# A change to a kernel

A Trainium2 kernel in Tile. Each change is traced through the code before it is run; then its result is given, and at the end why.

## The inputs

From the reference program:

~~~python
kernel_name = 'mk_xattn_ffn_d2_seqx_r8_b64c0d'
~~~

The reference program's inputs, by name, type and shape:

~~~text
x: float32 [16, 128, 256]
fside_S2_0: float32 [128]
ctx_2048: float32 [16, 128, 256]
L0_xattn_k: float32 [16, 256]
L0_ffn_W: float32 [256, 256]
L0_ffn_bias: float32 [256]
L0_ffn_rw1: float32 [64, 256]
L0_ffn_rb1: float32 [64]
L0_ffn_rw2: float32 [32, 64]
L0_ffn_rb2: float32 [32]
L0_ffn_A: float32 [16, 16, 256]
L0_ffn_B: float32 [16, 256, 16]
L0_ffn_gates: float32 [16]
L1_xattn_wq: float32 [256, 256]
L1_xattn_bq: float32 [256]
L1_xattn_wkv: float32 [512, 256]
L1_xattn_bkv: float32 [512]
L1_xattn_wp: float32 [256, 256]
L1_xattn_bp: float32 [256]
L1_ffn_router_w: float32 [32, 256]
L1_ffn_expert_bias: float32 [32]
L1_ffn_gate_w: float32 [32, 128, 256]
L1_ffn_up_w: float32 [32, 128, 256]
L1_ffn_down_w: float32 [32, 256, 128]
L1_ffn_shared_gate_w: float32 [128, 256]
L1_ffn_shared_up_w: float32 [128, 256]
L1_ffn_shared_down_w: float32 [256, 128]
~~~

## The kernel

This version passes the check below.

~~~python
from contextlib import ExitStack
import concourse.bass as bass
import concourse.tile as tile
from concourse import mybir
from concourse.masks import make_identity
from concourse._compat import with_exitstack
F32 = mybir.dt.float32
U32 = mybir.dt.uint32
I32 = mybir.dt.int32
ET = mybir.EngineType
AF = mybir.ActivationFunctionType
ALU = mybir.AluOpType
AX = mybir.AxisListType
P = 128
B = 16
S = 128
D = 256
NC2 = D // P
NH = 8
NF = S // NH
G = 4
NG = B // G
GT = G * S
E0, R0 = 16, 16
RH = 64
HEADS, DH = 16, 16
HW = 32
E1, TOPK, HID = 32, 4, 128
T = B * S
NDYN = T * TOPK // P - 1
NBLK = E1 + NDYN
RB = T // P
NRB = E1 * RB + 1
ZB = 4
XW = D + 2
NO_ROW = 2 * T * TOPK
EPS = 1e-5
ROUND = 12582912.0
RSQRT_BITS = float(0x5F3759DF)
@with_exitstack
def kernel_body(
    ctx: ExitStack,
    tc: tile.TileContext,
    x,
    ctxT,
    kpad,
    skip,
    rw1T,
    rb1,
    rw2T,
    rb2,
    gates,
    AT,
    WT,
    BT,
    bias0,
    wq,
    bq,
    wkvT,
    bk,
    bv,
    wp,
    bp,
    rwT,
    ebias,
    moe_w,
    out,
):
    nc = tc.nc
    V, A, PE, GP = nc.vector, nc.scalar, nc.tensor, nc.gpsimd
    keep = ctx.enter_context(tc.tile_pool(name="keep", bufs=1))
    psum = {}
    def open_psum(name, **banks):
        if psum:
            psum.pop("pool").__exit__(None, None, None)
        pool = tc.tile_pool(name=name, bufs=1, space=bass.MemoryType.PSUM, reuse_waits="tile")
        psum.update(pool=pool, tiles=pool.__enter__(), banks=banks)
    def bank(tag, name):
        return psum["tiles"].tile([P, 512], F32, tag=tag, name=name, bufs=psum["banks"][tag])
    def ps_a(name):
        return bank("a", name)
    def ps_b(name):
        return bank("b", name)
    def ps_c(name):
        return bank("c", name)
    open_psum("ps_conv", a=4, b=2, c=2)
    flip = [0]
    def evacuate(dst, src):
        flip[0] ^= 1
        if flip[0]:
            V.tensor_copy(dst, src)
        else:
            A.copy(dst, src)
    ident = keep.tile([P, P], F32, name="ident")
    make_identity(nc, ident)
    flipped = keep.tile([P, P], F32, name="flipped")
    GP.memset(flipped, 0.0)
    GP.affine_select(
        out=flipped, in_=flipped, compare_op=ALU.not_equal, fill=1.0,
        base=1 - P, pattern=[[1, P]], channel_multiplier=1,
    )
    minus_round = keep.tile([P, 1], F32, name="minus_round")
    GP.memset(minus_round, -ROUND)
    iota_u = keep.tile([P, E1], U32, name="iota_u")
    GP.iota(iota_u, pattern=[[1, E1]], base=0, channel_multiplier=0)
    iota_f = keep.tile([P, E1], F32, name="iota_f")
    V.tensor_copy(iota_f, iota_u)
    tri = keep.tile([P, P], F32, name="tri")
    GP.memset(tri, 1.0)
    GP.affine_select(
        out=tri, in_=tri, compare_op=ALU.is_gt, fill=0.0,
        base=0, pattern=[[1, P]], channel_multiplier=-1,
    )
    ones = keep.tile([P, P], F32, name="ones")
    GP.memset(ones, 1.0)
    upto = keep.tile([E1, 2, E1], F32, name="upto")
    GP.memset(upto, 1.0)
    GP.affine_select(
        out=upto[:, 0, :], in_=upto[:, 0, :], compare_op=ALU.is_ge, fill=0.0,
        base=0, pattern=[[1, E1]], channel_multiplier=-1,
    )
    V.tensor_copy(upto[:, 1, :], ident[:E1, :E1])
    row0 = keep.tile([P, E1], F32, name="row0")
    V.tensor_scalar(row0, iota_f, float(T), None, ALU.mult)
    full = keep.tile([P, RB - 1], F32, name="full")
    V.tensor_scalar(full, iota_f[:, 1:RB], float(P), None, ALU.mult)
    part_u = keep.tile([P, 1], U32, name="part_u")
    GP.iota(part_u, pattern=[[0, 1]], base=0, channel_multiplier=1)
    part_f = keep.tile([P, 1], F32, name="part_f")
    V.tensor_copy(part_f, part_u)
    def layernorm_stats(src, n, pool, name):
        mv = pool.tile([P, n, 2], F32, tag="ln_mv", name=f"mv_{name}")
        for j in range(n):
            st = pool.tile([P, 6], F32, tag="ln_st", name=f"st_{name}_{j}", bufs=4)
            V.bn_stats(st, src[:, j, :])
            V.bn_aggr(mv[:, j, :], st)
        hv = pool.tile([P, n], F32, tag="ln_hv", name=f"hv_{name}")
        V.tensor_scalar(hv, mv[:, :, 1], EPS, None, ALU.add)
        rs = pool.tile([P, n], F32, tag="ln_rs", name=f"rs_{name}")
        V.tensor_scalar(rs.bitcast(I32), hv.bitcast(I32), -0.5, RSQRT_BITS, ALU.mult, ALU.add)
        V.tensor_scalar(hv, hv, -0.5, None, ALU.mult)
        nb = pool.tile([P, n], F32, tag="ln_nb", name=f"nb_{name}")
        for _ in range(3):
            V.tensor_tensor(nb, rs, rs, ALU.mult)
            V.tensor_tensor(nb, nb, hv, ALU.mult)
            V.scalar_tensor_tensor(rs, nb, 1.5, rs, ALU.add, ALU.mult)
        V.scalar_tensor_tensor(nb, mv[:, :, 0], -1.0, rs, ALU.mult, ALU.mult)
        return rs, nb
    def normalize(dst, src, n, rs, nb):
        for j in range(n):
            A.activation(
                dst[:, j, :], src[:, j, :], AF.Identity, bias=nb[:, j : j + 1], scale=rs[:, j : j + 1]
            )
    def layernorm(dst, src, n, pool, name):
        rs, nb = layernorm_stats(src, n, pool, name)
        normalize(dst, src, n, rs, nb)
    def transpose_two(dst, src, j0, name, copy=None):
        pt = ps_b(f"pt_{name}_{j0}")
        ptv = pt.rearrange("p (j c s) -> p j c s", j=2, c=NC2)
        for j in range(2):
            for c in range(NC2):
                PE.transpose(ptv[:, j, c, :], src[:, j0 + j, c * P : (c + 1) * P], ident)
        (copy or evacuate)(dst[:, :, j0 : j0 + 2, :].rearrange("p c j s -> p j c s"), ptv)
    def transpose_pair(dst, src, name):
        for j0 in range(0, src.shape[1], 2):
            transpose_two(dst, src, j0, name)
    def quantize(dst, src, n, pool, name):
        am = pool.tile([P, n], F32, tag="q_am", name=f"am_{name}")
        V.tensor_reduce(am, src, AX.X, ALU.max, apply_absolute_value=True)
        sc = pool.tile([P, n], F32, tag="q_sc", name=f"sc_{name}")
        V.tensor_scalar(sc, am, 1.0 / 127.0, 1e-8, ALU.mult, ALU.max)
        rs = pool.tile([P, n], F32, tag="q_rs", name=f"rsc_{name}")
        V.reciprocal(rs, sc)
        for j in range(n):
            V.tensor_scalar(dst[:, j, :], src[:, j, :], rs[:, j : j + 1], ROUND, ALU.mult, ALU.add)
        return sc
    def unquantize(dst, n, sc):
        for j in range(n):
            V.tensor_scalar(
                dst[:, j, :], dst[:, j, :], ROUND, sc[:, j : j + 1], ALU.subtract, ALU.mult
            )
    xs_dram = tc.dram_tile([NRB * P, XW], F32, name="xs_dram")
    ys_dram = tc.dram_tile([T * TOPK, D], F32, name="ys_dram")
    x1 = [keep.tile([P, G, D], F32, name=f"x1_{g}") for g in range(NG)]
    rows_i = keep.tile([P, B, TOPK], I32, name="rows_i")
    hit = keep.tile([P, B, E1], F32, name="hit")
    before = keep.tile([P, B + 1, E1], F32, name="before")
    V.memset(before[:, 0, :], 0.0)
    result_u = keep.tile([P, B, TOPK], U32, name="result_u")
    GP.iota(result_u, pattern=[[P * TOPK, B], [1, TOPK]], base=0, channel_multiplier=TOPK)
    mid_pool = tc.tile_pool(name="mid", bufs=1)
    mid = mid_pool.__enter__()
    kTs = [mid.tile([P, NC2, 2, GT], F32, name=f"kT_{i}") for i in range(2)]
    vas = [mid.tile([P, G, HEADS, HW], F32, name=f"va_{i}") for i in range(2)]
    cT = mid.tile([P, NC2, B, S], F32, name="cT")
    cTf = cT.rearrange("p c b s -> p c (b s)")
    wkv_sb = mid.tile([P, NC2, 2 * D], F32, name="wkv_sb")
    bv_bc = mid.tile([P, D], F32, name="bv_bc")
    with tc.tile_pool(name="conv", bufs=1) as cp:
        xs = []
        for g in range(NG):
            t = cp.tile([P, G, D], F32, name=f"xs_{g}")
            nc.sync.dma_start(t, x[g * G : (g + 1) * G].rearrange("b s d -> s b d"))
            xs.append(t)
        HB = B // 2
        for hf in range(2):
            cols = slice(hf * HB * S, (hf + 1) * HB * S)
            A.dma_start(cTf[:, :, cols], ctxT[:, cols].rearrange("(c p) t -> p c t", p=P))
        tt = cp.tile([P, NF, D], F32, name="tt")
        row = kpad.shape[1]
        for f in range(0, NF, 2):
            tr = cp.tile([P, 2, D], F32, tag="tr", name=f"tr_{f}", bufs=3)
            nc.sync.dma_start(tr, bass.AP(kpad.tensor, f * row, [[1, P], [row, 2], [1, D]]))
            pt = ps_c(f"ptt_{f}")
            PE.matmul(pt, flipped, tr.rearrange("p f l -> p (f l)"), start=True, stop=True)
            evacuate(tt[:, f : f + 2, :].rearrange("p f l -> p (f l)"), pt)
        skip_bc = cp.tile([P, S], F32, name="skip_bc")
        A.dma_start(skip_bc, skip.partition_broadcast(P))
        def load(src, shape, name, pool=keep, eng=None):
            t = pool.tile(shape, F32, name=name)
            (eng or nc.sync).dma_start(t, src)
            return t
        chunked = "(c p) o -> p c o"
        nc.sync.dma_start(wkv_sb, wkvT.rearrange(chunked, p=P))
        bk_sb = load(bk, [P, NC2], "bk_sb")
        nc.sync.dma_start(bv_bc, bv.partition_broadcast(P))
        rw1_sb = load(rw1T.rearrange(chunked, p=P), [P, NC2, RH], "rw1_sb")
        rb1_sb = load(rb1, [RH, 1], "rb1_sb")
        rw2_sb = load(rw2T, [RH, E0], "rw2_sb")
        rb2_bc = load(rb2.partition_broadcast(P), [P, E0], "rb2_bc")
        gates_bc = load(gates.partition_broadcast(P), [P, E0], "gates_bc")
        at_sb = load(AT.rearrange(chunked, p=P), [P, NC2, E0 * R0], "at_sb")
        wt_sb = load(WT.rearrange(chunked, p=P), [P, NC2, D], "wt_sb")
        bt_sb = load(BT.rearrange(chunked, p=P), [P, NC2, D], "bt_sb")
        bias0_bc = load(bias0.partition_broadcast(P), [P, D], "bias0_bc")
        bq_sb = load(bq, [P, NC2], "bq_sb")
        bp_bc = load(bp.partition_broadcast(P), [P, D], "bp_bc")
        rw_sb = load(rwT.rearrange(chunked, p=P), [P, NC2, E1], "rw_sb")
        eb_bc = load(ebias.partition_broadcast(P), [P, E1], "eb_bc")
        rbg = keep.tile([P, E0], F32, name="rbg")
        GP.tensor_tensor(rbg, rb2_bc, gates_bc, ALU.add)
        odd = cp.tile([P, 1], U32, name="odd")
        V.tensor_scalar(odd, part_u, DH, None, ALU.bitwise_and)
        kq = keep.tile([P, 2], F32, name="kq")
        V.tensor_scalar(kq[:, 1:2], odd, 0.25 / DH, None, ALU.mult)
        V.tensor_scalar(kq[:, 0:1], kq[:, 1:2], -1.0, 0.25, ALU.mult, ALU.add)
        bkq = keep.tile([P, NC2, 2], F32, name="bkq")
        for i in range(2):
            V.tensor_scalar(bkq[:, :, i], bk_sb, kq[:, i : i + 1], None, ALU.mult)
        zero = cp.tile([P, 2 * XW], F32, name="zero")
        GP.memset(zero, 0.0)
        for e in range(E1):
            rows = xs_dram[e * T : e * T + ZB * P]
            nc.sync.dma_start(
                rows.rearrange("(m p n) d -> p m (n d)", p=P, n=2),
                zero.unsqueeze(1).to_broadcast([P, ZB // 2, 2 * XW]),
            )
        nc.sync.dma_start(xs_dram[E1 * T :], zero[:, :XW])
        vT = cp.tile([P, NC2, B, S], F32, name="vT")
        for g in range(NG):
            xn = cp.tile([P, G, D], F32, tag="xn1", name=f"xn1_{g}", bufs=2)
            layernorm(xn, xs[g], G, cp, f"a{g}")
            transpose_pair(vT[:, :, g * G : (g + 1) * G, :], xn, f"v{g}")
        oT = cp.tile([P, NC2, B, S], F32, name="oT")
        cube = [P, HB, NH, NH]
        for hf in range(2):
            bs = slice(hf * HB, (hf + 1) * HB)
            for f in range(NF):
                ch = slice(f * NH, (f + 1) * NH)
                kv = []
                for c in range(NC2):
                    t = cp.tile([P, 512], F32, tag=f"kv{c}", name=f"kv{c}_{hf}_{f}", bufs=3)
                    GP.tensor_tensor(
                        t.rearrange("p (b j i) -> p b j i", b=HB, j=NH),
                        vT[:, c, bs, ch].unsqueeze(2).to_broadcast(cube),
                        cT[:, c, bs, ch].unsqueeze(3).to_broadcast(cube),
                        ALU.mult,
                    )
                    kv.append(t)
                y = [ps_a(f"y{c}_{hf}_{f}") for c in range(NC2)]
                PE.matmul(y[0], tt[:, f, 0:P], kv[0], start=True, stop=True)
                PE.matmul(y[1], tt[:, f, P:D], kv[0], start=True, stop=False)
                PE.matmul(y[1], tt[:, f, 0:P], kv[1], start=False, stop=True)
                for c in range(NC2):
                    pr = cp.tile([P, 512], F32, tag="pr", name=f"pr{c}_{hf}_{f}", bufs=3)
                    prv = pr.rearrange("p (b j i) -> p b j i", b=HB, j=NH)
                    V.tensor_tensor(
                        prv,
                        y[c].rearrange("p (b j i) -> p b j i", b=HB, j=NH),
                        cT[:, c, bs, ch].unsqueeze(2).to_broadcast(cube),
                        ALU.mult,
                    )
                    V.tensor_reduce(oT[:, c, bs, ch], prv, AX.X, ALU.add)
            for c in range(NC2):
                flat = [P, HB, S]
                t1 = cp.tile(flat, F32, tag="sk1", name=f"sk1_{hf}_{c}", bufs=1)
                GP.tensor_tensor(t1, vT[:, c, bs, :], cT[:, c, bs, :], ALU.mult)
                GP.tensor_tensor(t1, t1, skip_bc.unsqueeze(1).to_broadcast(flat), ALU.mult)
                sk = cp.tile([P, HB * NF], F32, tag="sk", name=f"sk_{hf}_{c}", bufs=2)
                V.tensor_reduce(
                    sk, t1.rearrange("p b (f i) -> p (b f) i", i=NH), AX.X, ALU.add
                )
                t2 = cp.tile([P, HB * NF, NH], F32, tag="sk2", name=f"sk2_{hf}_{c}", bufs=1)
                GP.tensor_tensor(
                    t2,
                    cT[:, c, bs, :].rearrange("p b (f j) -> p (b f) j", j=NH),
                    sk.unsqueeze(2).to_broadcast([P, HB * NF, NH]),
                    ALU.mult,
                )
                ov = oT[:, c, bs, :].rearrange("p b (f j) -> p (b f) j", j=NH)
                GP.tensor_tensor(ov, ov, t2, ALU.add)
            for b0 in range(hf * HB, (hf + 1) * HB, 2):
                po = ps_b(f"po_{b0}")
                pov = po.rearrange("p (j c l) -> p j c l", j=2, c=NC2)
                for j in range(2):
                    for c in range(NC2):
                        PE.transpose(pov[:, j, c, :], oT[:, c, b0 + j, :], ident)
                g, j0 = divmod(b0, G)
                V.tensor_tensor(
                    x1[g][:, j0 : j0 + 2, :],
                    xs[g][:, j0 : j0 + 2, :],
                    po.rearrange("p (j d) -> p j d", j=2),
                    ALU.add,
                )
    sync_dep = mybir.DependencyInfo(mybir.DependencyClass.Sync, mybir.DependencyReason.DATA)
    scatters, results = [], []
    def apart(ins, group, done):
        tc.declare_no_dep(ins, group=group, reason="disjoint rows")
        tc.add_to_no_dep_group(group, ins)
        done.append(ins)
    def after(ins, done):
        for d in done:
            tc.add_manual_dep(ins, d.name, sync_dep, reason="rows of all")
    at_pool = tc.tile_pool(name="at", bufs=2, reuse_waits="tile")
    gw = at_pool.__enter__()
    rt_pool = tc.tile_pool(name="rt", bufs=2, side="right", reuse_waits="tile")
    rt = rt_pool.__enter__()
    for t in vas:
        GP.memset(t, 0.0)
        GP.memset(t[:, :, :, DH : DH + 1], 1.0)
    wsh = rt.tile([P, moe_w.shape[2]], F32, name="wsh", bufs=1)
    nc.sync.dma_start(wsh, moe_w[E1])
    acc = x1
    open_psum("ps_groups", s=3, b=2, v=1, c=2)
    def onehot(dst, idx, n, name):
        V.tensor_tensor(
            dst,
            iota_f[:, :n].unsqueeze(1).to_broadcast([P, G, n]),
            idx.unsqueeze(2).to_broadcast([P, G, n]),
            ALU.is_equal,
        )
    def top8(src, name, pool):
        n = src.shape[1]
        mx = pool.tile([P, n, 8], F32, tag="mx", name=f"mx_{name}")
        ix = pool.tile([P, n, 8], U32, tag="ix", name=f"ix_{name}")
        for j in range(n):
            V.max(mx[:, j, :], src[:, j, :])
            V.max_index(ix[:, j, :], mx[:, j, :], src[:, j, :])
        ixf = pool.tile([P, n, 8], F32, tag="ixf", name=f"ixf_{name}")
        V.tensor_copy(ixf, ix)
        return mx, ixf
    wdT = {nm: keep.tile([P, NC2, NC2, P], F32, name=f"{nm}_dT") for nm in ("wq", "wp")}
    wqdT, wpdT = [wdT[nm].rearrange("p c o s -> p c (o s)") for nm in ("wq", "wp")]
    def quantized_weights():
        for i, (nm, src) in enumerate((("wq", wq), ("wp", wp))):
            w = rt.tile([P, NC2, D], F32, tag=f"gu{i}", name=f"{nm}_sb", bufs=1)
            nc.sync.dma_start(w, src.rearrange("(c p) o -> p c o", p=P))
            wd = rt.tile([P, NC2, D], F32, tag="pick", name=f"{nm}_d", bufs=1)
            yield
            sc = quantize(wd, w, NC2, gw, nm)
            yield
            unquantize(wd, NC2, sc)
            yield
            yield
            transpose_pair(wdT[nm], wd, nm)
            yield
    def keys_values(t4):
        cols = slice(t4 * GT, (t4 + 1) * GT)
        for o in range(NC2):
            pk = ps_c(f"pk_{t4}_{o}")
            for c in range(NC2):
                PE.matmul(
                    pk, wkv_sb[:, c, o * P : (o + 1) * P], cTf[:, c, cols],
                    start=(c == 0), stop=(c == NC2 - 1),
                )
            V.tensor_scalar(
                kTs[t4 % 2][:, o, 0, :], pk, kq[:, 0:1], bkq[:, o, 0:1], ALU.mult, ALU.add
            )
            A.activation(
                kTs[t4 % 2][:, o, 1, :], pk, AF.Identity, bias=bkq[:, o, 1:2], scale=kq[:, 1:2]
            )
            yield
        for b in range(t4 * G, (t4 + 1) * G):
            pv = ps_c(f"pv_{b}")
            for c in range(NC2):
                PE.matmul(
                    pv[:, :D], cT[:, c, b, :], wkv_sb[:, c, D : 2 * D],
                    start=(c == 0), stop=(c == NC2 - 1),
                )
            V.tensor_tensor(
                vas[t4 % 2][:, b % G, :, 0:DH],
                pv[:, :D].rearrange("p (h d) -> p h d", d=DH),
                bv_bc.rearrange("p (h d) -> p h d", d=DH),
                ALU.add,
            )
            yield
    def prepare(g):
        xn = gw.tile([P, G, D], F32, tag="xn", name=f"xn2_{g}")
        rs, nb = layernorm_stats(x1[g], G, gw, f"b{g}")
        yield
        normalize(xn, x1[g], G, rs, nb)
        GP.tensor_tensor(x1[g], x1[g], bias0_bc.unsqueeze(1).to_broadcast([P, G, D]), ALU.add)
        yield
        xT = gw.tile([P, NC2, G, S], F32, tag="xT", name=f"xT2_{g}")
        yield
        for j0 in range(0, G, 2):
            transpose_two(xT, xn, j0, f"f{g}", A.copy)
            yield
        xTf = xT.rearrange("p c j s -> p c (j s)")
        ph = ps_c(f"ph_{g}")
        for c in range(NC2):
            PE.matmul(ph[:RH, :], rw1_sb[:, c, :], xTf[:, c, :], start=(c == 0), stop=(c == NC2 - 1))
        hT = gw.tile([RH, GT], F32, tag="hT", name=f"hT_{g}")
        A.activation(hT, ph[:RH, :], AF.Silu, bias=rb1_sb)
        yield
        yield
        pl = ps_c(f"pl_{g}")
        plv = pl[:, : G * E0].rearrange("p (j e) -> p j e", j=G)
        for j in range(G):
            PE.matmul(plv[:, j, :], hT[:, j * S : (j + 1) * S], rw2_sb, start=True, stop=True)
        small = [P, G, E0]
        lg = gw.tile(small, F32, tag="lg0", name=f"lg0_{g}")
        V.tensor_tensor(lg, plv, rbg.unsqueeze(1).to_broadcast(small), ALU.add)
        yield
        mx, ixf = top8(lg, f"r{g}", gw)
        yield
        df = gw.tile([P, G], F32, tag="df", name=f"df_{g}")
        V.tensor_tensor(df, mx[:, :, 1], mx[:, :, 0], ALU.subtract)
        e2 = gw.tile([P, G], F32, tag="e2", name=f"e2_{g}")
        A.activation(e2, df, AF.Exp)
        yield
        c1 = gw.tile([P, G], F32, tag="c1", name=f"c1_{g}")
        V.tensor_scalar(c1, e2, 1.0, None, ALU.add)
        V.reciprocal(c1, c1)
        c2 = gw.tile([P, G], F32, tag="c2", name=f"c2_{g}")
        V.tensor_tensor(c2, e2, c1, ALU.mult)
        co = gw.tile(small, F32, tag="co", name=f"co_{g}")
        oh = gw.tile(small, F32, tag="oh0", name=f"oh0_{g}")
        onehot(co, ixf[:, :, 0], E0, "co")
        V.tensor_tensor(co, co, c1.unsqueeze(2).to_broadcast(small), ALU.mult)
        onehot(oh, ixf[:, :, 1], E0, "oh")
        V.tensor_tensor(oh, oh, c2.unsqueeze(2).to_broadcast(small), ALU.mult)
        V.tensor_tensor(co, co, oh, ALU.add)
        wxs = {}
        for j0 in range(0, G, 2):
            pa = ps_c(f"pa_{g}_{j0}")
            pav = pa.rearrange("p (j e r) -> p j e r", j=2, e=E0)
            for j in range(2):
                for c in range(NC2):
                    PE.matmul(
                        pa[:, j * D : (j + 1) * D], xT[:, c, j0 + j, :], at_sb[:, c, :],
                        start=(c == 0), stop=(c == NC2 - 1),
                    )
            wx = gw.tile([P, 2, E0, R0], F32, tag="wx", name=f"wx_{g}_{j0}")
            V.tensor_tensor(
                wx, pav, co[:, j0 : j0 + 2, :].unsqueeze(3).to_broadcast([P, 2, E0, R0]), ALU.mult
            )
            wxs[j0] = wx
            yield
        yield
        for j0 in range(0, G, 2):
            wxT = gw.tile([P, NC2, 2, S], F32, tag="wxT", name=f"wxT_{g}_{j0}")
            transpose_two(wxT, wxs[j0].rearrange("p j e r -> p j (e r)"), 0, f"w{g}_{j0}", A.copy)
            yield
            pf = ps_c(f"pf_{g}_{j0}")
            for j in range(2):
                o = pf[:, j * D : (j + 1) * D]
                for c in range(NC2):
                    PE.matmul(o, xT[:, c, j0 + j, :], wt_sb[:, c, :], start=(c == 0), stop=False)
                for c in range(NC2):
                    PE.matmul(o, wxT[:, c, j, :], bt_sb[:, c, :], start=False, stop=(c == NC2 - 1))
            V.tensor_tensor(
                x1[g][:, j0 : j0 + 2, :], x1[g][:, j0 : j0 + 2, :],
                pf.rearrange("p (j d) -> p j d", j=2), ALU.add,
            )
            yield
        xn = gw.tile([P, G, D], F32, tag="xn", name=f"xn3_{g}")
        rs, nb = layernorm_stats(x1[g], G, gw, f"c{g}")
        yield
        normalize(xn, x1[g], G, rs, nb)
        GP.tensor_tensor(x1[g], x1[g], bp_bc.unsqueeze(1).to_broadcast([P, G, D]), ALU.add)
        yield
        yield
        sc = quantize(xn, xn, G, gw, f"x{g}")
        yield
        unquantize(xn, G, sc)
        yield
        yield
        xT = gw.tile([P, NC2, G, S], F32, tag="xT", name=f"xT3_{g}")
        for j0 in range(0, G, 2):
            transpose_two(xT, xn, j0, f"q{g}", A.copy)
            yield
        yield
        qT = gw.tile([P, NC2, GT], F32, tag="qT", name=f"qT_{g}", bufs=3)
        for o in range(NC2):
            pq = ps_c(f"pq_{g}_{o}")
            for c in range(NC2):
                PE.matmul(
                    pq, wqdT[:, c, o * P : (o + 1) * P], xT[:, c].rearrange("p j s -> p (j s)"),
                    start=(c == 0), stop=(c == NC2 - 1),
                )
            A.activation(qT[:, o, :], pq, AF.Identity, bias=bq_sb[:, o : o + 1])
        ready[g] = qT
        yield
    ready = {}
    def attention():
        n_steps = 4 * B
        exs, pts, eTs, pvs, ods, scs = {}, {}, {}, {}, {}, {}
        ss = {}
        for n in range(n_steps + 8):
            if n < n_steps:
                b, r = divmod(n, 4)
                g, j = divmod(b, G)
                if r % 2 == 0:
                    seq = slice(j * S, (j + 1) * S)
                    for i in range(2):
                        ss[n + i] = bank("s", f"s_{n + i}")
                    for c in range(NC2):
                        for i in range(2):
                            rows = slice((r + i) * HW, (r + i + 1) * HW)
                            PE.matmul(
                                ss[n + i][:, c * 2 * S : (c + 1) * 2 * S].rearrange("p (h m) -> p h m", h=2),
                                ready[g][rows, c, seq], kTs[g % 2][rows, c, :, seq],
                                start=True, stop=True, tile_position=((r + i) * HW, 0),
                            )
                sc = ss.pop(n)
                scv = sc.rearrange("p (a m) -> p a m", a=4)
                nm = gw.tile([P, 4], F32, tag="nm", name=f"nm_{n}", bufs=4)
                V.tensor_reduce(nm, scv, AX.X, ALU.max)
                ex = gw.tile([P, 4, S], F32, tag="ex", name=f"ex_{n}", bufs=4)
                V.tensor_tensor(
                    ex, scv, nm.unsqueeze(2).to_broadcast([P, 4, S]), ALU.subtract
                )
                A.activation(ex, ex, AF.Exp)
                exs[n] = ex
            m = n - 2
            if 0 <= m < n_steps:
                ex = exs.pop(m)
                pt = ps_b(f"pe_{m}")
                for a in range(4):
                    PE.transpose(pt[:, a * S : (a + 1) * S], ex[:, a, :], ident)
                eT = gw.tile([P, 4, S], F32, tag="eT", name=f"eT_{m}", bufs=3)
                A.copy(eT.rearrange("p a n -> p (a n)"), pt)
                eTs[m] = eT
            m = n - 3
            if 0 <= m < n_steps:
                b, r = divmod(m, 4)
                if r == 0:
                    pvs[b] = bank("v", f"pav_{b}")
                eT = eTs.pop(m)
                g, j = divmod(b, G)
                for a in range(4):
                    PE.matmul(
                        pvs[b][a * HW : (a + 1) * HW, r * S : (r + 1) * S],
                        vas[g % 2][:, j, a // 2 * NH + r * 2 + a % 2, :], eT[:, a, :], start=True, stop=True,
                        tile_position=(0, a * HW),
                    )
                if r == 3:
                    oh = gw.tile([P, 4, S], F32, tag="oh", name=f"oh_{b}", bufs=1)
                    A.copy(oh.rearrange("p r n -> p (r n)"), pvs.pop(b))
                    ods[b] = oh
            m = n - 4
            if 0 <= m < n_steps and m % 4 == 3:
                b = m // 4
                oh = ods.pop(b)
                po = ps_c(f"po_{b}")
                for r in range(4):
                    PE.transpose(po[:, r * S : (r + 1) * S], oh[:, r, :], ident)
                pov = po.rearrange("p (h d) -> p h d", d=HW)
                rd = gw.tile([P, HEADS], F32, tag="rd", name=f"rd_{b}")
                V.reciprocal(rd, pov[:, :, DH])
                ob = gw.tile([P, 1, D], F32, tag="ob", name=f"ob_{b}")
                V.tensor_tensor(
                    ob.rearrange("p one (h d) -> p (one h) d", d=DH), pov[:, :, 0:DH],
                    rd.unsqueeze(2).to_broadcast([P, HEADS, DH]), ALU.mult,
                )
                ods[b] = gw.tile([P, 1, D], F32, tag="od", name=f"od_{b}")
                scs[b] = quantize(ods[b], ob, 1, gw, f"o{b}")
            m = n - 6
            if 0 <= m < n_steps and m % 4 == 3:
                b = m // 4
                od = ods.pop(b)
                pt = ps_b(f"pot_{b}")
                for c in range(NC2):
                    PE.transpose(pt[:, c * P : (c + 1) * P], od[:, 0, c * P : (c + 1) * P], ident)
                oTb = gw.tile([P, NC2, S], F32, tag="oTb", name=f"oTb_{b}")
                A.activation(
                    oTb.rearrange("p c n -> p (c n)"), pt[:, :D], AF.Identity, bias=minus_round
                )
                ods[b] = oTb
            m = n - 7
            if 0 <= m < n_steps and m % 4 == 3:
                b = m // 4
                g, j = divmod(b, G)
                oTb = ods.pop(b)
                pp = ps_c(f"pp_{b}")
                for c in range(NC2):
                    PE.matmul(
                        pp[:, :D], oTb[:, c, :], wpdT[:, c, :], start=(c == 0), stop=(c == NC2 - 1)
                    )
                V.scalar_tensor_tensor(
                    acc[g][:, j, :], pp[:, :D], scs.pop(b), acc[g][:, j, :], ALU.mult, ALU.add
                )
            yield
    xT4s = {}
    def route(b0, n):
        g, j0 = divmod(b0, G)
        src = acc[g][:, j0 : j0 + n, :]
        m = 2 if b0 == B - 4 else G
        xe = rt.tile([P, m, TOPK, XW], F32, tag=f"xe{m}", name=f"xe_{b0}", bufs=1)[:, :n]
        rs, nb = layernorm_stats(src, n, rt, f"d{b0}")
        yield
        normalize(xe[:, :, 0, :D], src, n, rs, nb)
        yield
        for j in range(n):
            A.copy(xe[:, j, 1:, :D], xe[:, j, 0:1, :D].to_broadcast([P, TOPK - 1, D]))
        GP.tensor_copy(xe[:, :, :, D].bitcast(U32), result_u[:, b0 : b0 + n, :])
        yield
        if j0 == 0:
            xT4s[g] = rt.tile([P, NC2, G, S], F32, tag="xT4", name=f"xT4_{g}")
        xT4 = xT4s[g][:, :, j0 : j0 + n, :]
        for j in range(0, n, 2):
            transpose_two(xT4, xe[:, :, 0, :D], j, f"m{b0}", A.copy)
            yield
        yield
        pl = ps_c(f"pr_{b0}")
        plv = pl[:, : n * E1].rearrange("p (j e) -> p j e", j=n)
        for j in range(n):
            for c in range(NC2):
                PE.matmul(
                    plv[:, j, :], xT4[:, c, j, :], rw_sb[:, c, :],
                    start=(c == 0), stop=(c == NC2 - 1),
                )
        shape = [P, n, E1]
        def tmp(name):
            return rt.tile(shape, F32, tag=name, name=f"{name}_{b0}", bufs=1)
        z = tmp("z")
        yield
        V.tensor_copy(z, plv)
        yield
        e = tmp("e")
        A.activation(e, z, AF.Abs)
        A.activation(e, e, AF.Exp, scale=-1.0)
        yield
        u = tmp("u")
        V.tensor_scalar(u, e, 1.0, None, ALU.add)
        yield
        ln = tmp("ln")
        A.activation(ln, u, AF.Ln)
        V.tensor_scalar(u, u, 1.0, None, ALU.subtract)
        one = tmp("one")
        V.tensor_scalar(one, u, 0.0, None, ALU.is_equal)
        V.tensor_tensor(u, u, one, ALU.add)
        V.reciprocal(u, u)
        yield
        V.tensor_tensor(ln, ln, u, ALU.mult)
        V.tensor_tensor(ln, ln, one, ALU.add)
        V.tensor_tensor(ln, ln, e, ALU.mult)
        V.scalar_tensor_tensor(z, z, 0.0, ln, ALU.max, ALU.add)
        sco = tmp("sco")
        yield
        A.activation(sco, z, AF.Sqrt)
        yield
        bsc = tmp("bsc")
        V.tensor_tensor(bsc, sco, eb_bc.unsqueeze(1).to_broadcast(shape), ALU.add)
        _, ixf = top8(bsc, f"m{b0}", rt)
        yield
        four = [P, n, TOPK, E1]
        oh = rt.tile(four, F32, tag="oh4", name=f"oh4_{b0}", bufs=1)
        V.tensor_tensor(
            oh, iota_f.unsqueeze(1).unsqueeze(1).to_broadcast(four),
            ixf[:, :, :TOPK].unsqueeze(3).to_broadcast(four), ALU.is_equal,
        )
        tiles = slice(b0, b0 + n)
        V.tensor_reduce(hit[:, tiles, :], oh.rearrange("p j k e -> p j e k"), AX.X, ALU.add)
        for j in range(b0, b0 + n):
            V.tensor_tensor(before[:, j + 1, :], before[:, j, :], hit[:, j, :], ALU.add)
        yield
        pr = ps_c(f"prank_{b0}")
        prv = pr[:, : n * E1]
        PE.matmul(prv, tri, hit[:, tiles, :].rearrange("p j e -> p (j e)"), start=True, stop=False)
        PE.matmul(prv, ones, before[:, tiles, :].rearrange("p j e -> p (j e)"), start=False, stop=True)
        pick = rt.tile(four, F32, tag="pick", name=f"pick_{b0}", bufs=1)
        V.tensor_tensor(pick, oh, sco.unsqueeze(2).to_broadcast(four), ALU.mult)
        share = rt.tile([P, n, TOPK], F32, tag="share", name=f"share_{b0}")
        V.tensor_reduce(share, pick, AX.X, ALU.add)
        sm = rt.tile([P, n], F32, tag="sm", name=f"sm_{b0}")
        V.tensor_reduce(sm, share, AX.X, ALU.add)
        V.tensor_scalar(sm, sm, 1e-20, None, ALU.add)
        V.reciprocal(sm, sm)
        V.tensor_tensor(
            xe[:, :, :, D + 1], share, sm.unsqueeze(2).to_broadcast([P, n, TOPK]), ALU.mult
        )
        row = tmp("row")
        V.tensor_tensor(
            row, prv.rearrange("p (j e) -> p j e", j=n),
            row0.unsqueeze(1).to_broadcast(shape), ALU.add,
        )
        V.tensor_tensor(pick, oh, row.unsqueeze(2).to_broadcast(four), ALU.mult)
        rows_f = rt.tile([P, n, TOPK], F32, tag="rows_f", name=f"rows_f_{b0}")
        V.tensor_reduce(rows_f, pick, AX.X, ALU.add)
        V.tensor_copy(rows_i[:, tiles, :], rows_f)
        for j in range(n):
            for k in range(TOPK):
                d = GP.indirect_dma_start(
                    out=xs_dram, in_=xe[:, j, k, :], in_offset=None,
                    out_offset=bass.IndirectOffsetOnAxis(ap=rows_i[:, b0 + j, k : k + 1], axis=0),
                )
                apart(d.ins, "scatter", scatters)
        yield
    up0 = NC2 * 2 * HID
    def shared_expert(g):
        xT4 = xT4s.pop(g)
        wgu = wsh[:, :up0].rearrange("p (c w i) -> p c w i", c=NC2, w=2)
        xTf = xT4.rearrange("p c j s -> p c (j s)")
        gu = []
        for w in range(2):
            pgu = ps_c(f"pg{w}_{g}")
            for c in range(NC2):
                PE.matmul(pgu, wgu[:, c, w, :], xTf[:, c, :], start=(c == 0), stop=(c == NC2 - 1))
            t = rt.tile([P, GT], F32, tag=f"gu{w}", name=f"gus{w}_{g}", bufs=1)
            V.tensor_scalar(t, pgu, 7.0, -7.0, ALU.min, ALU.max)
            gu.append(t)
            yield
        gc, uc = gu
        A.activation(gc, gc, AF.Silu)
        V.tensor_tensor(uc, gc, uc, ALU.mult)
        yield
        for j0 in range(0, G, 2):
            pd = ps_c(f"pd_{g}_{j0}")
            for j in range(2):
                PE.matmul(
                    pd[:, j * D : (j + 1) * D],
                    uc[:, (j0 + j) * S : (j0 + j + 1) * S], wsh[:, up0 : up0 + D],
                    start=True, stop=True,
                )
            V.tensor_tensor(
                acc[g][:, j0 : j0 + 2, :], acc[g][:, j0 : j0 + 2, :],
                pd.rearrange("p (j d) -> p j d", j=2), ALU.add,
            )
            yield
    left = keep.tile([P, NBLK], F32, name="left")
    table = keep.tile([1, 2, P], I32, name="table")
    none = keep.tile([P, NBLK], I32, name="none")
    bits = keep.tile([P, NBLK], I32, name="bits")
    def block_table():
        pn = ps_c("pn")
        PE.matmul(pn[:E1, 0:1], before[:, B, :], ones[:, 0:1], start=True, stop=True)
        n = rt.tile([E1, 1], F32, name="n_e", bufs=1)
        yield
        V.tensor_copy(n, pn[:E1, 0:1])
        own = rt.tile([E1, E1], F32, name="own", bufs=1)
        V.tensor_scalar(own, ident[:E1, :E1], n, None, ALU.mult)
        pw = bank("v", "pw")
        PE.matmul(pw[:, :E1], ones[:E1, :], own, start=True, stop=True)
        yield
        V.tensor_copy(left[:, :E1], pw[:, :E1])
        over = rt.tile([E1, RB - 1], F32, name="over", bufs=1)
        V.tensor_scalar(over, full[:E1, :], n, None, ALU.is_lt)
        more = rt.tile([E1, 1], F32, name="more", bufs=1)
        V.tensor_reduce(more, over, AX.X, ALU.add)
        more_bc = rt.tile([E1, P], F32, name="more_bc", bufs=1)
        V.tensor_copy(more_bc, more.to_broadcast([E1, P]))
        pc = ps_c("pc")
        PE.matmul(pc[:, : 2 * E1], more_bc, upto.rearrange("p a e -> p (a e)"), start=True, stop=True)
        yield
        cm = rt.tile([P, 2, E1], F32, name="cm", bufs=1)
        V.tensor_copy(cm.rearrange("p a e -> p (a e)"), pc[:, : 2 * E1])
        past = rt.tile([P, E1], F32, name="past", bufs=1)
        V.tensor_scalar(past, cm[:, 0, :], part_f, None, ALU.is_le)
        er = rt.tile([P, 2], F32, name="er", bufs=1)
        V.tensor_reduce(er[:, 0:1], past, AX.X, ALU.add)
        V.tensor_tensor(past, past, cm[:, 1, :], ALU.mult)
        off = rt.tile([P, 1], F32, name="off", bufs=1)
        V.tensor_reduce(off, past, AX.X, ALU.add)
        V.scalar_tensor_tensor(off, off, -1.0, part_f, ALU.mult, ALU.add)
        V.tensor_scalar(off, off, 1.0, None, ALU.add)
        V.scalar_tensor_tensor(er[:, 1:2], er[:, 0:1], float(RB), off, ALU.mult, ALU.add)
        V.tensor_scalar(er[:, 1:2], er[:, 1:2], float(E1 * RB), None, ALU.min)
        of = rt.tile([P, E1], F32, name="of", bufs=1)
        V.tensor_scalar(of, iota_f, er[:, 0:1], None, ALU.is_equal)
        V.tensor_tensor(of, of, left[:, :E1], ALU.mult)
        rest = rt.tile([P, 1], F32, name="rest", bufs=1)
        V.tensor_reduce(rest, of, AX.X, ALU.add)
        V.scalar_tensor_tensor(rest, off, -float(P), rest, ALU.mult, ALU.add)
        more_own = rt.tile([NDYN, NDYN], F32, name="more_own", bufs=1)
        V.tensor_scalar(more_own, ident[:NDYN, :NDYN], rest[:NDYN, :], None, ALU.mult)
        PE.matmul(pw[:, E1:NBLK], ones[:NDYN, :], more_own, start=True, stop=True)
        yield
        V.tensor_copy(left[:, E1:NBLK], pw[:, E1:NBLK])
        V.tensor_scalar(er[:, 0:1], er[:, 0:1], float(E1 - 1), None, ALU.min)
        pe = ps_c("per")
        for i in range(2):
            PE.matmul(pe[0:1, i * P : (i + 1) * P], er[:, i : i + 1], ident, start=True, stop=True)
        yield
        V.tensor_copy(table.rearrange("p a q -> p (a q)"), pe[0:1, : 2 * P])
        free = rt.tile([P, NBLK], F32, name="free", bufs=1)
        V.tensor_scalar(free, left, part_f, None, ALU.is_le)
        V.tensor_scalar(none, free, float(NO_ROW), None, ALU.mult)
        V.tensor_scalar(bits, free, 1.0, None, ALU.subtract)
        yield
    xs_blocks = xs_dram.rearrange("(n p) d -> n p d", p=P)
    def load_rows(b, rb):
        xb = yp.tile([P, XW], F32, tag="xb", name=f"xb_{b}", bufs=14)
        ld = nc.sync.dma_start(xb, xs_blocks[rb].rearrange("n p d -> (n p) d"))
        after(ld.ins, scatters)
        return xb
    def turn(b, xb):
        pt = ps_b(f"xbt_{b}")
        for c in range(NC2):
            PE.transpose(pt[:, c * P : (c + 1) * P], xb[:, c * P : (c + 1) * P], ident)
        xbT = yp.tile([P, NC2, P], F32, tag="xbT", name=f"xbT_{b}", bufs=4)
        evacuate(xbT.rearrange("p c n -> p (c n)"), pt[:, :D])
        return xbT
    def hidden(b, xbT, w):
        pgu = ps_a(f"pgu_{b}")
        if b < E1:
            for i in range(2):
                for c in range(NC2):
                    PE.matmul(
                        pgu[:, i * P : (i + 1) * P], w((c * 2 + i) * HID, HID), xbT[:, c, :],
                        start=(c == 0), stop=(c == NC2 - 1),
                    )
        else:
            for c in range(NC2):
                PE.matmul(
                    pgu[:, : 2 * P], xbT[:, c, :], w(c * 2 * HID, 2 * HID),
                    start=(c == 0), stop=(c == NC2 - 1),
                )
        gu = yp.tile([P, 2, P], F32, tag="gu", name=f"gu_{b}", bufs=3)
        V.tensor_scalar(
            gu.rearrange("p w n -> p (w n)"), pgu[:, : 2 * P], 7.0, -7.0, ALU.min, ALU.max
        )
        A.activation(gu[:, 0, :], gu[:, 0, :], AF.Silu)
        hb = yp.tile([P, P], F32, tag="hb", name=f"hb_{b}", bufs=5)
        V.tensor_tensor(hb, gu[:, 0, :], gu[:, 1, :], ALU.mult)
        return hb
    def turn_hidden(b, hr):
        pt = ps_b(f"hbt_{b}")
        PE.transpose(pt[:, :P], hr, ident)
        hb = yp.tile([P, P], F32, tag="hbT", name=f"hbT_{b}", bufs=3)
        evacuate(hb, pt[:, :P])
        return hb
    def down(b, xb, hb, w):
        pd = ps_c(f"pdb_{b}")
        PE.matmul(pd[:, :D], hb, w(up0, D), start=True, stop=True)
        yb = yp.tile([P, D], F32, tag="yb", name=f"yb_{b}", bufs=16)
        A.activation(yb, pd[:, :D], AF.Copy, scale=xb[:, D + 1 : D + 2])
        ri = yp.tile([P, 1], I32, tag="ri", name=f"ri_{b}", bufs=16)
        V.tensor_scalar(
            ri, xb[:, D : D + 1].bitcast(I32), bits[:, b : b + 1], none[:, b : b + 1],
            ALU.bitwise_and, ALU.bitwise_or,
        )
        d = GP.indirect_dma_start(
            out=ys_dram, in_=yb, in_offset=None,
            out_offset=bass.IndirectOffsetOnAxis(ap=ri, axis=0),
            bounds_check=T * TOPK - 1, oob_is_err=False,
        )
        apart(d.ins, "results", results)
    def combine(g):
        for j in range(g * G, (g + 1) * G):
            yg = yp.tile([P, TOPK * D], F32, tag="yg", name=f"yg_{j}", bufs=6)
            eng = nc.sync if j % 2 else nc.scalar
            ld = eng.dma_start(
                yg, ys_dram[j * P * TOPK : (j + 1) * P * TOPK].rearrange("(p k) d -> p (k d)", p=P)
            )
            after(ld.ins, results)
            E = GP if j % 3 == 2 else V
            E.tensor_tensor(yg[:, : 2 * D], yg[:, : 2 * D], yg[:, 2 * D :], ALU.add)
            E.tensor_tensor(yg[:, :D], yg[:, :D], yg[:, D : 2 * D], ALU.add)
            E.tensor_tensor(acc[g][:, j % G, :], acc[g][:, j % G, :], yg[:, :D], ALU.add)
            if j % 2:
                nc.sync.dma_start(
                    out[j - 1 : j + 1].rearrange("b s d -> s b d"), acc[g][:, j % G - 1 : j % G + 1, :]
                )
    def chain(*stages):
        for stage in stages:
            yield from stage
    def turns(*stages):
        stages = list(stages)
        while stages:
            stages = [st for st in stages if next(st, stages) is not stages]
    def later(stage, n):
        for _ in range(n):
            yield
        yield from stage
    turns(prepare(0), later(prepare(1), 4), later(keys_values(0), 8), later(quantized_weights(), 8))
    attend = attention()
    behind = ahead = iter(())
    for g in range(NG):
        ahead = chain(
            ahead,
            keys_values(g + 1) if g + 1 < NG else (),
            prepare(g + 2) if g + 2 < NG else (),
        )
        for r in range(16):
            next(attend)
            if g and r == 7:
                behind = chain(behind, route((g - 1) * G, G), *([shared_expert(g - 1)] if g - 1 < 2 else []))
            for _ in range(2 if g + 1 < NG else 4):
                next(ahead, None)
                next(behind, None)
    turns(ahead)
    behind = chain(behind, route(B - 4, 2))
    turns(attend, behind, behind, behind)
    at_pool.__exit__(None, None, None)
    mid_pool.__exit__(None, None, None)
    wt_pool = ctx.enter_context(tc.tile_pool(name="wt", bufs=1, reuse_waits="tile"))
    wts = wt_pool.tile([P, E1, moe_w.shape[2]], F32, name="wts")
    EARLY = 12
    for e in range(EARLY):
        nc.sync.dma_start(wts[:, e, :], moe_w[e])
    turns(route(B - 2, 2))
    turns(block_table(), chain(shared_expert(NG - 2), shared_expert(NG - 1)))
    rt_pool.__exit__(None, None, None)
    open_psum("ps_blocks", a=4, b=2, c=2)
    yp = ctx.enter_context(tc.tile_pool(name="yp", bufs=1, reuse_waits="tile"))
    def own_weights(e):
        return lambda at, n: wts[:, e, at : at + n]
    def further_weights(q):
        e = nc.values_load(
            table[0:1, 0, q : q + 1], engines=[ET.PE], min_val=0, max_val=E1 - 1,
            skip_runtime_bounds_check_because="a count of experts",
        )
        return lambda at, n: wts[:, bass.ds(e, 1), at : at + n].rearrange("p o n -> p (o n)")
    def row_block(q):
        rb = nc.values_load(
            table[0:1, 1, q : q + 1], engines=[ET.SP], min_val=0, max_val=NRB - 1,
            skip_runtime_bounds_check_because="a block of the table",
        )
        return bass.ds(rb, 1)
    LEAD, TURN, LAG = 8, 2, 3
    xbs, xbTs, hbs, ws = {}, {}, {}, {}
    for i in range(-LEAD, NBLK + LAG):
        if 0 <= i < E1 - EARLY:
            A.dma_start(wts[:, EARLY + i, :], moe_w[EARLY + i])
        b = i + LEAD
        if b < NBLK:
            xbs[b] = load_rows(b, slice(b * RB, b * RB + 1) if b < E1 else row_block(b - E1))
        b = i + TURN
        if 0 <= b < NBLK:
            xbTs[b] = turn(b, xbs[b])
        if 0 <= i < NBLK:
            ws[i] = own_weights(i) if i < E1 else further_weights(i - E1)
            hbs[i] = hidden(i, xbTs.pop(i), ws[i])
        b = i - LAG + 1
        if E1 <= b < NBLK:
            hbs[b] = turn_hidden(b, hbs[b])
        b = i - LAG
        if 0 <= b < NBLK:
            down(b, xbs.pop(b), hbs.pop(b), ws.pop(b))
    for g in range(NG):
        combine(g)
    psum.pop("pool").__exit__(None, None, None)
def _inputs(i):
    import numpy as np
    def a(name):
        return np.asarray(i[name])
    k = a("L0_xattn_k")
    kpad = np.zeros((NF, P - 1 + D), k.dtype)
    kpad[:, P - 1 :] = k
    gu = np.stack([a("L1_ffn_gate_w"), a("L1_ffn_up_w")], 1)
    gus = np.stack([a("L1_ffn_shared_gate_w"), a("L1_ffn_shared_up_w")], 0)[None]
    gu = np.concatenate([gu, gus], 0)
    gu = gu.reshape(E1 + 1, 2, HID, NC2, P).transpose(0, 4, 3, 1, 2).reshape(E1 + 1, P, -1)
    dn = np.concatenate([a("L1_ffn_down_w"), a("L1_ffn_shared_down_w")[None]], 0)
    moe_w = np.concatenate([gu, dn.transpose(0, 2, 1)], 2)
    wkv, bkv = a("L1_xattn_wkv"), a("L1_xattn_bkv")
    def columns(v):
        return v.reshape(NC2, P).T
    return {
        "x": a("x"),
        "ctxT": a("ctx_2048").transpose(2, 0, 1).reshape(D, B * S),
        "kpad": kpad,
        "skip": a("fside_S2_0").reshape(1, S),
        "rw1T": a("L0_ffn_rw1").T,
        "rb1": a("L0_ffn_rb1").reshape(RH, 1),
        "rw2T": a("L0_ffn_rw2")[:E0].T,
        "rb2": a("L0_ffn_rb2")[:E0].reshape(1, E0),
        "gates": a("L0_ffn_gates").reshape(1, E0),
        "AT": a("L0_ffn_A").reshape(E0 * R0, D).T,
        "WT": a("L0_ffn_W").T,
        "BT": a("L0_ffn_B").transpose(0, 2, 1).reshape(E0 * R0, D),
        "bias0": a("L0_ffn_bias").reshape(1, D),
        "wq": a("L1_xattn_wq"),
        "bq": columns(a("L1_xattn_bq")),
        "wkvT": wkv.T,
        "bk": columns(bkv[:D]),
        "bv": bkv[D:].reshape(1, D),
        "wp": a("L1_xattn_wp").reshape(D, NC2, 4, 2, DH).transpose(0, 2, 1, 3, 4).reshape(D, D),
        "bp": a("L1_xattn_bp").reshape(1, D),
        "rwT": a("L1_ffn_router_w").T,
        "ebias": a("L1_ffn_expert_bias").reshape(1, E1),
        "moe_w": moe_w,
    }
def kernel(**inputs):
    import numpy as _np
    import concourse.bacc as _bacc
    import concourse.tile as _tile
    from concourse import mybir as _mybir
    from concourse.bass_utils import run_bass_kernel_spmd as _run
    nc = _bacc.Bacc("TRN2", target_bir_lowering=False, num_devices=1)
    arrays, args = {}, []
    for name, v in _inputs(inputs).items():
        v = _np.ascontiguousarray(v)
        arrays[f"in_{name}_dram"] = v
        args.append(
            nc.dram_tensor(f"in_{name}_dram", v.shape, _mybir.dt.from_np(v.dtype), kind="ExternalInput").ap()
        )
    args.append(nc.dram_tensor("out_0_dram", (B, S, D), F32, kind="ExternalOutput").ap())
    with _tile.TileContext(nc) as tc:
        kernel_body(tc, *args)
    r = _run(nc, [arrays], core_ids=[0])
    return r.results[0]["out_0_dram"]
~~~

## The check

Each version is built for the chip and then run in the instruction-level simulator with its race detector on. The run must end, and the outputs must be finite and agree with the reference within bounds. A version can fail by a data race, a semaphore race, a deadlock, NaN or inf, wrong values, a read of memory that it has not written, or a refusal by the build. The simulator fills memory that was never written with NaN and refuses most reads of bytes that still belong to an earlier tile. Tile gives a tile its slot at its first write; tiles of one tag take their slots in the order in which the code first writes them, while other ready work may be reordered; a deadlock over slots is found when the kernel is built. The race detector takes semaphore waits and drains, with what follows from them, as order. Queue order serves between TensorE's matmuls and transposes, except in the row-tile case below; on another engine it does not order a compute instruction's write after an earlier compute instruction's read, whatever the distance. It also counts as data races, when nothing orders them, two engines on one PSUM bank and 32-partition quadrant, reads included; two matmuls from different row tiles of one tiling mode into one bank and quadrant; and two Pool instructions in which different Q7 cores both read or both write the same 16 partitions, the cores being counted from each operand's start partition. A wait on an engine's compute instruction covers its earlier compute instructions. Most reads of SBUF or PSUM bytes last written under another tensor's name are refused, padding included.

## Change 1, to the kernel above

~~~diff
--- before.py
+++ after.py
@@ -1,4 +1,4 @@
-from contextlib import ExitStack
+from contextlib import ExitStack, nullcontext
 import concourse.bass as bass
 import concourse.tile as tile
 from concourse import mybir
@@ -536,7 +536,9 @@
                 sc = ss.pop(n)
                 scv = sc.rearrange("p (a m) -> p a m", a=4)
                 nm = gw.tile([P, 4], F32, tag="nm", name=f"nm_{n}", bufs=4)
-                V.tensor_reduce(nm, scv, AX.X, ALU.max)
+                mx = V.tensor_reduce(nm, scv, AX.X, ALU.max)
+                for _ in range(1 if n < n_steps - 16 else 2):
+                    pace(mx.ins)
                 ex = gw.tile([P, 4, S], F32, tag="ex", name=f"ex_{n}", bufs=4)
                 V.tensor_tensor(
                     ex, scv, nm.unsqueeze(2).to_broadcast([P, 4, S]), ALU.subtract
@@ -613,6 +615,18 @@
                 )
             yield
     xT4s = {}
+    waiting = []
+    def scatter():
+        xe, b, j, k = waiting.pop(0)
+        d = GP.indirect_dma_start(
+            out=xs_dram, in_=xe[:, j, k, :], in_offset=None,
+            out_offset=bass.IndirectOffsetOnAxis(ap=rows_i[:, b, k : k + 1], axis=0),
+        )
+        apart(d.ins, "scatter", scatters)
+        return d.ins
+    def pace(ins):
+        if waiting:
+            tc.add_manual_dep(scatter(), ins.name, sync_dep, reason="one by one")
     def route(b0, n):
         g, j0 = divmod(b0, G)
         src = acc[g][:, j0 : j0 + n, :]
@@ -710,13 +724,10 @@
         rows_f = rt.tile([P, n, TOPK], F32, tag="rows_f", name=f"rows_f_{b0}")
         V.tensor_reduce(rows_f, pick, AX.X, ALU.add)
         V.tensor_copy(rows_i[:, tiles, :], rows_f)
-        for j in range(n):
-            for k in range(TOPK):
-                d = GP.indirect_dma_start(
-                    out=xs_dram, in_=xe[:, j, k, :], in_offset=None,
-                    out_offset=bass.IndirectOffsetOnAxis(ap=rows_i[:, b0 + j, k : k + 1], axis=0),
-                )
-                apart(d.ins, "scatter", scatters)
+        waiting.extend((xe, b0 + j, j, k) for j in range(n) for k in range(TOPK))
+        if g + 1 == NG:
+            while waiting:
+                scatter()
         yield
     up0 = NC2 * 2 * HID
     def shared_expert(g):
@@ -896,6 +907,7 @@
         yield from stage
     turns(prepare(0), later(prepare(1), 4), later(keys_values(0), 8), later(quantized_weights(), 8))
     attend = attention()
+    HURRY = 400
     behind = ahead = iter(())
     for g in range(NG):
         ahead = chain(
@@ -904,7 +916,8 @@
             prepare(g + 2) if g + 2 < NG else (),
         )
         for r in range(16):
-            next(attend)
+            with tc.high_priority(HURRY) if g + 1 == NG else nullcontext():
+                next(attend)
             if g and r == 7:
                 behind = chain(behind, route((g - 1) * G, G), *([shared_expert(g - 1)] if g - 1 < 2 else []))
             for _ in range(2 if g + 1 < NG else 4):
@@ -912,7 +925,13 @@
                 next(behind, None)
     turns(ahead)
     behind = chain(behind, route(B - 4, 2))
-    turns(attend, behind, behind, behind)
+    def hurried():
+        while True:
+            with tc.high_priority(HURRY):
+                if next(attend, turns) is turns:
+                    return
+            yield
+    turns(hurried(), behind, behind, behind)
     at_pool.__exit__(None, None, None)
     mid_pool.__exit__(None, None, None)
     wt_pool = ctx.enter_context(tc.tile_pool(name="wt", bufs=1, reuse_waits="tile"))
@@ -943,7 +962,7 @@
     xbs, xbTs, hbs, ws = {}, {}, {}, {}
     for i in range(-LEAD, NBLK + LAG):
         if 0 <= i < E1 - EARLY:
-            A.dma_start(wts[:, EARLY + i, :], moe_w[EARLY + i])
+            tc.keep_in_program_order(A.dma_start(wts[:, EARLY + i, :], moe_w[EARLY + i]))
         b = i + LEAD
         if b < NBLK:
             xbs[b] = load_rows(b, slice(b * RB, b * RB + 1) if b < E1 else row_block(b - E1))
~~~

### Trace

1. The hunks, in order.
   - The import adds `nullcontext`.
   - In `attention`, the max reduce is kept as `mx`, and `pace(mx.ins)` is called once per step for n < 48 and twice from n = 48. It touches the `s` banks, `nm` and, through `pace`, the Pool scatters.
   - New `waiting`, `scatter` and `pace`: the scatter reads an `xe` tile and `rows_i`, writes `xs_dram`, and gets a Sync edge on the reduce.
   - `route` now queues its 4n scatters and flushes them only when `g + 1 == NG`. The tag involved is `xe4`, `bufs=1`.
   - `HURRY = 400`, then `high_priority` around `next(attend)` for g = 3.
   - `hurried()` replaces `attend` in the `turns` call that also runs `behind`.
   - `tc.keep_in_program_order` wraps the late weight loads into `wts`.

2. Names. `sync_dep`, `apart` and `scatters` are defined before any generator runs. `waiting` and `pace` are bound before the first `next(attend)`. `add_manual_dep(scatter(), ins.name, ...)` has the same argument form as `after`, so the scatter waits for the reduce. The late-bound names resolve.

3. When does route(0) fill `waiting`? Counting the yields of `route` for n = 4: stats 1, normalize 2, copies 3, two transposes 4 and 5, blank 6, `z` 7, copy 8, `e` 9, `u` 10, `ln` 11, `sco` 12, Sqrt 13, `top8` 14, `before` 15, rank and scatter part 16. So segment 16 holds `waiting.extend`. Route(0) joins `behind` at g = 1, r = 7, and each trip runs two `next(behind, None)`. Segments 1,2 run at r = 7 and 15,16 at r = 14. The attention step of that trip is n = 16 + 14 = 30, already issued.

4. Draining of the 16 entries. `1 if n < n_steps - 16`, with n_steps = 64, gives one scatter per step below 48. The first is issued at n = 31 and the sixteenth at n = 46 (g = 2, r = 14), each waiting for the max reduce of its own step. Nothing else drains it, since `if g + 1 == NG` is false for b0 = 0.

5. When does the next tile of tag `xe4` appear? `shared_expert(0)` has 5 yields, and they run at n = 31 to 33. Then `behind` is empty until g = 2, r = 7, that is n = 39, where route(4) joins. Trip n = 39 runs its segments 1 and 2. Segment 2 is `normalize(xe[:, :, 0, :D], ...)`, the first write of `xe_4`. By then scatters n = 31..39 exist, nine of them. Seven more readers of `xe_0` are traced at n = 40..46.

6. Does that late read corrupt `xe_0`? Tag `xe4` has one slot, and a tile's release depends on all its accessors, the seven late scatters included. So `xe_4` cannot get the slot until the scatter of n = 46 has run, and overwritten data is not the outcome. The question becomes whether mx_46 can run without `xe_4`.

7. What route(4) places in shared tags. Trip n = 40 runs attention step 40 first (which writes `pe_38`), then segments 3 and 4. Segment 4 is `transpose_two(xT4, xe[:, :, 0, :D], 0, ...)`, and its `ps_b` tile `pt_m4_0` is first written by a PE transpose that reads `xe_4`. Trip n = 41 begins with attention step 41, m = 39, which makes `pe_39` from `ps_b` too. Tiles of one tag are first written in code order, so `pe_39` and all later `pe_m` stand behind `pt_m4_0`, which stands behind `xe_4`.

8. What mx_46 needs. `s_46` and `s_47` are made at n = 46. Tag `s` has 3 banks, so `s_46` needs one of `s_43`, `s_44`, `s_45` released. Each is released after its subtract writes `ex_43` or a later `ex`. Tag `ex` has `bufs=4`, so `ex_43` needs one of `ex_39..ex_42` released. Each of those is released only after its transposes into `pe_39..pe_42`.

9. Closing the loop: scatter 16 waits for mx_46 → bank for `s_46` → subtract into `ex_43` → transposes of `pe_39` → `pt_m4_0` first → `xe_4` written → slot of `xe_0` → scatter 16. Every edge is a data edge, a slot edge or the new manual edge. Could reordering escape it? Priorities only pick among ready instructions, and none of these becomes ready. `high_priority` is not active at g = 2. In the version before, the 16 scatters were issued in segment 16 with no edge on attention, so `xe_0` was released without needing mx_46, and the loop did not exist.

10. Could the count be off by enough to save it? The last scatter would have to depend on a step whose reduce runs with at most `ex_39..ex_42` filled. mx_43 needs no `ex_43`, and neither do mx_44 and mx_45: their banks follow from `s_40..s_42`, whose subtracts fill `ex_40..ex_42`. The sixteenth entry is at 46, one beyond. The count rests on extend at n = 30. The trip calls `next(attend)` before `behind`, so n = 30 cannot serve an entry. The margin is negative by one step, and the loop holds.

11. Route(8) has the same shape: it joins at n = 55, and route(4) extends at n = 46 after step 46. One scatter goes at n = 47, then two per step from n = 48, so 1 + 16 ≥ 16 by n = 55. All entries are issued by step 55, before `xe_8` is first written. That transition is clear; only the one from route(0) to route(4) fails.

12. Remaining places. For g = 3, route(12) and route(14) flush everything, so `scatters` is complete before `load_rows` takes its edges. `hurried` yields once per attention step and returns at exhaustion. Its sentinel `turns` is never yielded, since attention yields None. The last hunk only orders loads on the ACT queue; which edges `keep_in_program_order` adds is not printed.

13. Weighing. No new operand is illegal and no buffer grows. The one fault is the slot cycle over `xe4`, `b`, `ex` and `s`, independent of timing and met while the build schedules, before any simulation. The forecast is a deadlock found at build.

Verdict before the run: it deadlocks (chance of passing: 7 in 100).

### Result

The version deadlocked.

~~~text
DeadlockException: Deadlock detected!
Tile xe_4_3142 (needed by I-3205, InstTensorCopy from kernel.py::641) is waiting for a slot of tag 'xe4' of pool 'rt' (bufs=1); all of that tag's slots are held by xe_0_2382.
Tile ex_43_3290 (needed by I-3291, InstTensorTensor from kernel.py::543) is waiting for a slot of tag 'ex' of pool 'at' (bufs=4); all of that tag's slots are held by ex_39_3110, ex_40_3187, ex_41_3218, ex_42_3254.
Tile s_46_3403 (needed by I-3405, InstMatmult from kernel.py::531) is waiting for a slot of tag 's' of pool 'ps_groups' (bufs=3); all of that tag's slots are held by s_43_3244, s_44_3327, s_45_3328.
If the tiles on a line above must be live at the same time, raise bufs= for their tag or give some of them another tag.
  line 1040, in kernel: with _tile.TileContext(nc) as tc:
~~~

## Trying a fix

Steps 4 to 10 found this fault: `xe_0` holds the one `xe4` slot that `xe_4` awaits, while `ex_43` and `s_46` wait behind it. A repair must trace every old scatter before `xe_4` is written; pacing two per step supplies that.

~~~diff
--- before.py
+++ after.py
@@ -538,5 +538,5 @@
                 nm = gw.tile([P, 4], F32, tag="nm", name=f"nm_{n}", bufs=4)
                 mx = V.tensor_reduce(nm, scv, AX.X, ALU.max)
-                for _ in range(1 if n < n_steps - 16 else 2):
+                for _ in range(2):
                     pace(mx.ins)
                 ex = gw.tile([P, 4, S], F32, tag="ex", name=f"ex_{n}", bufs=4)
~~~

The sixteen scatters of `xe_0` now fall on steps 31 to 38, before trip 39 writes `xe_4`; those of `xe_4` fall on 47 to 54, before `xe_8` at 55. For `xe_8`, steps 59 to 63 take ten and route(12) flushes six before route(14) reuses the tag. No buffer grows. What remains is a fault in the `high_priority` or `keep_in_program_order` hunks that the deadlock hid, which seems unlikely. Chance of passing: 88 in 100.

The patched version passed the check.

The run confirms that the deadlock is gone and that nothing behind it fails the check; it was not run on a chip. It is a cure that keeps the edges and gives up the one-per-step spacing before n = 48. "must trace every old scatter before `xe_4` is written" is too strong: by step 10 the last edge could sit on the reduce of n = 45. No run tested the other hunks alone.

## Why change 1 failed

The deciding rules are slot release only after every reader, and first writes of one tag in code order. The second is in the stated check; the first is how Tile releases a slot, and the holders in the message fit it. The `pt_m4_0` link is not printed and stays likely. Before the change the scatters were issued inside `route` and waited for no reduce of `attention`, so the slot of `xe4` never depended on a later step.

On a chip. The build stops while the instructions are being ordered, so no program exists and nothing reaches a chip.

The trace in hindsight. Steps 8 and 9 decided it, with the count of steps 3 and 4; the loop and the counts in them hold. Step 9 is loose where it calls every edge a data edge, a slot edge or the manual edge: the link from `pe_39` to `pt_m4_0` is the order of first writes within one tag. Step 5 rightly names `normalize` as the first write in the code; the message lists a tensor copy as the instruction that waits for the slot, and other ready work may be reordered. Step 12 leaves `keep_in_program_order` open; the patched version keeps that line and passes the check.

To carry over. When a manual dependency ties the readers of a tile to later steps of another pipeline, find the last step tied. Check whether that step can run before the tile's successor gets the slot, following the tags that the two pipelines share and also those that only one of them uses, as `ex` and `s` here.
